# A change to a kernel

A Trainium2 kernel in Tile for eight cores. Each change is traced through the code before it is run; then its result is given, and at the end why.

## The inputs

From the reference program:

~~~python
kernel_name = 'mk_adaln_d1_jaxref_r8_ee359a'
~~~

The reference program's inputs, by name, type and shape, before any split over the cores:

~~~text
L0_attn_x: bfloat16 [4, 256, 512]
L0_attn_Wq: bfloat16 [512, 512]
L0_attn_Wk: bfloat16 [512, 128]
L0_attn_Wv: bfloat16 [512, 128]
L0_attn_Wo: bfloat16 [512, 512]
L0_ffn_w12: bfloat16 [1024, 512]
L0_ffn_b12: bfloat16 [1024]
L0_ffn_w3: bfloat16 [512, 512]
L0_ffn_b3: bfloat16 [512]
L0_c: bfloat16 [4, 512]
L0_wmod: bfloat16 [512, 3072]
~~~

## The kernel

This version passes the check below.

~~~python
import numpy as np
import ml_dtypes
import concourse.bass as bass
from concourse import mybir
from concourse.libnrt import (
    TRN2_NUM_CORES_PER_NODE,
    PhysicalAddress,
    get_dma_mask_from_physical,
    logical_to_physical_core_id,
)
A = mybir.ActivationFunctionType
O = mybir.AluOpType
BF = mybir.dt.bfloat16
F32 = mybir.dt.float32
CORES = ("core_a", "core_b", "hbm")
GROUPS = [list(range(8))]
def input_shard_spec():
    return {
        "L0_attn_x": (("core_a", "core_b"), None, None),
        "L0_ffn_w12": (CORES, None),
        "L0_ffn_w3": (CORES, None),
        "L0_wmod": (None, CORES),
    }
def _consts():
    inv = 1.0 / 10000.0 ** (np.arange(0, 16, 2) / 16.0)
    rot = np.zeros((128, 128), np.float32)
    for j in range(4):
        b = 32 * j
        for r in range(8):
            for a, c in ((r, r), (r + 24, r), (r + 8, r + 8), (r + 16, r + 8),
                         (r + 8, r + 16), (r + 16, r + 16), (r, r + 24), (r + 24, r + 24)):
                rot[b + a, b + c] = 1.0
    perm = np.zeros((2, 128, 256), np.float32)
    rest = np.zeros((2, 128, 256 + 128 + 128), np.float32)
    for h in range(2):
        order = [np.arange(64) + 64 * blk for blk in (h, 1 - h, 3 - h, 2 + h)]
        t0 = np.concatenate(order[:2])
        t1 = np.concatenate(order[2:])
        tok = np.concatenate([t0, t1])
        ang = tok[None, :] * inv[:, None]
        cos, sin = np.cos(ang), np.sin(ang)
        rest[h, :, 0:256] = np.tile(np.concatenate([cos, cos, sin, -sin], 0), (4, 1))
        for k, t in enumerate((t0, t1)):
            perm[h, t - 128 * k, 128 * k + np.arange(128)] = 1.0
            rest[h, :, 256 + 64 * k:320 + 64 * k] = t[:, None] <= t[None, :64]
        rest[h, :, 384:512] = rot
    return perm.astype(ml_dtypes.bfloat16), rest.astype(ml_dtypes.bfloat16)
def kernel(tc, ins, outs):
    E = mybir.EngineType
    with (
        tc.sbuf_pool(name="sb", bufs=1) as sb,
        tc.psum_pool(name="ps", bufs=1) as ps,
        tc.manual_schedule(engines={E.PE, E.Activation, E.DVE, E.Pool, E.SP}),
    ):
        _body(tc, ins, outs, sb, ps)
def _body(tc, ins, outs, sb, ps):
    nc = tc.nc
    E = mybir.EngineType
    pe, dve, act, pool, sp = nc.tensor, nc.vector, nc.scalar, nc.gpsimd, nc.sync
    ins = {k: v[tuple(slice(None) for _ in v.shape)] for k, v in ins.items()}
    x, out = ins["L0_attn_x"], outs[0][:, :, :]
    cperm, crest = _consts()
    cperm = nc.inline_tensor(cperm, name="adaln_perm")
    crest = nc.inline_tensor(crest, name="adaln_rest")
    def T(name, shape, dt=BF, **kw):
        return sb.tile(shape, dt, name=name, **kw)
    def S(name, dt=F32):
        return ps.tile([128, 2, 512 if dt is F32 else 1024], dt, tag="S", bufs=2, name=name)
    def OB(name, shape, dt=F32):
        return ps.tile(list(shape), dt, tag="o", bufs=2, name=name)
    def TB(name, shape, dt=F32):
        return ps.tile(list(shape), dt, tag="t", bufs=2, name=name)
    ones = T("ones", [128, 512])
    onef = T("onef", [128, 1], F32)
    eps = T("eps", [128, 1], F32)
    vz = T("vz", [128, 2, 8, 48])
    oz = T("oz", [128, 48])
    every = T("every", [128, 7, 512])
    ident = T("ident", [128, 128])
    sel = T("sel", [8, 8, 128])
    c16 = T("c16", [16, 128])
    wm = T("wm", [128, 4, 384])
    x01 = T("x01", [128, 2, 512])
    xt = [x01[:, k, :] for k in range(2)]
    pmt = T("pmt", [128, 256])
    cst = T("cst", [128, 512])
    wk = T("wk", [128, 4, 128])
    wv = T("wv", [128, 4, 128])
    wq = [T(f"wq{s}", [128, 4, 256]) for s in range(2)]
    wo = T("wo", [128, 4, 512])
    w12s = T("w12s", [128, 512])
    w3s = T("w3s", [64, 512])
    b12 = T("b12", [1, 1024])
    b3 = T("b3", [1, 512])
    kp = "(c p) f -> p c f"
    wmd = ins["L0_wmod"].rearrange(kp, p=128)
    wqd = ins["L0_attn_Wq"].rearrange(kp, p=128)
    sp.dma_start(out=x01[:], in_=x[0].rearrange("(k p) f -> p k f", p=128))
    sp.dma_start(out=c16[:], in_=ins["L0_c"].rearrange("b (c p) -> (b c) p", p=128))
    sp.dma_start(out=wm[:, 0:2], in_=wmd[:, 0:2])
    sp.dma_start(out=wm[:, 2:4], in_=wmd[:, 2:4])
    pid = sp.partition_id()
    h01 = pid % 2
    sp.dma_start(out=pmt[:], in_=cperm[bass.ds(h01, 1), :, :].rearrange("o p f -> (o p) f"))
    sp.dma_start(out=wq[0][:], in_=wqd[:, :, 0:256])
    act.preload_act_table(A.Silu)
    rope = cst[:, 0:256]
    mask = [cst[:, 256:320], cst[:, 320:384]]
    rotP = cst[:, 384:512]
    perm = [pmt[:, 0:128], pmt[:, 128:256]]
    dve.memset(ones[:], 1.0)
    pool.affine_select(out=ident[:], in_=ones[:, 0:128], pattern=[[-1, 128]], compare_op=O.is_equal,
                       fill=0.0, base=0, channel_multiplier=1)
    pool.memset(eps[:], 1e-5)
    pool.memset(onef[:], 1.0)
    pool.memset(vz[:], 0.0)
    pool.memset(oz[:], 0.0)
    pool.memset(oz[:, 16:32], 1.0)
    pool.tensor_copy(sel[:], ident[0:8, 0:8].unsqueeze(2).to_broadcast([8, 8, 128]))
    early = S("early")
    def warm(n, cols=512):
        for _ in range(n):
            pe.matmul(early[:, 0, 0:cols], ones[:, 0:128], ones[:, 0:cols], start=True, stop=True)
    warm(4)
    sc16 = T("sc16", [16, 128])
    sct = T("sct", [128, 4, 4])
    act.activation(sc16[:], c16[:], A.Silu)
    act.preload_act_table_set("natural_log_exp_and_others")
    act.dma_start(out=wk[:], in_=ins["L0_attn_Wk"].rearrange(kp, p=128))
    pool.memset(every[:], 0.0)
    warm(1)
    warm(1, 192)
    pct = TB("pct", (128, 16), BF)
    pe.transpose(pct[:], sc16[:], ident[0:16, 0:16])
    mv = [T(f"mv{k}", [128, 2], F32) for k in range(3)]
    rs = [T(f"rs{k}", [128, 1], F32) for k in range(3)]
    hn = [T(f"hn{k}", [128, 512]) for k in range(2)]
    def stats(k, srcs):
        st = T(f"st{k}", [128, len(srcs), 6], F32)
        for i, src in enumerate(srcs):
            dve.bn_stats(st[:, i, :], src)
        dve.bn_aggr(mv[k][:], st[:].rearrange("p n s -> p (n s)"))
    def norm_x(k):
        dve.tensor_scalar(hn[k][:], xt[k][:], mv[k][:, 0:1], rs[k][:, 0:1], op0=O.subtract, op1=O.mult)
    stats(0, [xt[0][:]])
    dve.tensor_copy(sct[:], pct[:].rearrange("p (b c) -> p c b", b=4))
    warm(1)
    warm(1, 128)
    pm = TB("pm", (128, 3, 4))
    def pm_mm(k):
        for j in range(3):
            pe.matmul(pm[:, j, :], wm[:, k, 128 * j:128 * (j + 1)], sct[:, k, :], start=k == 0 and j == 0, stop=k == 3,
                      skip_group_check=True)
    pm_mm(0)
    pm_mm(1)
    pm_mm(2)
    pm_mm(3)
    warm(1)
    warm(1, 256)
    wk2 = T("wk2", [128, 4, 8, 2, 16])
    wk5 = wk[:].rearrange("p c (g d) -> p c g d", g=8)
    msend = T("msend", [128, 8, 3], F32)
    st1 = T("st1", [128, 1, 6], F32)
    dve.bn_stats(st1[:, 0, :], xt[1][:])
    for h in range(2):
        dve.tensor_scalar(msend[:].rearrange("p (b h) j -> p b h j", h=2)[:, :, h, :],
                          pm[:].rearrange("p j b -> p b j"), 1.0, None, op0=O.mult)
    dve.bn_aggr(mv[1][:], st1[:].rearrange("p n s -> p (n s)"))
    act.activation(rs[0][:], mv[0][:, 1:2], A.Ln, bias=eps[:, 0:1])
    act.activation(rs[1][:], mv[1][:, 1:2], A.Ln, bias=eps[:, 0:1])
    act.activation(rs[0][:], rs[0][:], A.Exp, scale=-0.5)
    act.activation(rs[1][:], rs[1][:], A.Exp, scale=-0.5)
    norm_x(0)
    norm_x(1)
    dve.tensor_copy(wk2[:], wk5.unsqueeze(3).to_broadcast([128, 4, 8, 2, 16]))
    act.copy(cst[0:1, 0:1], msend[0:1, 0, 0:1])
    sp.dma_start(out=cst[:], in_=crest[bass.ds(h01, 1), :, :].rearrange("o p f -> (o p) f"))
    sp.dma_start(out=wq[1][:], in_=wqd[:, :, 256:512])
    sp.dma_start(out=wv[:], in_=ins["L0_attn_Wv"].rearrange(kp, p=128))
    sp.dma_start(out=w12s[:], in_=ins["L0_ffn_w12"])
    sp.dma_start(out=w3s[:], in_=ins["L0_ffn_w3"])
    wod = ins["L0_attn_Wo"].rearrange("(s a i d) f -> s i a d f", s=2, a=8, i=2, d=16)
    for s in range(2):
        for i in range(2):
            sp.dma_start(out=wo[:, 2 * s + i, :], in_=wod[s, i])
    sp.dma_start(out=b12[:], in_=ins["L0_ffn_b12"].unsqueeze(0))
    sp.dma_start(out=b3[:], in_=ins["L0_ffn_b3"].unsqueeze(0))
    modr = T("modr", [128, 8, 3], F32)
    with tc.collective(replica_groups=GROUPS, shared_outs=[modr[:]], sems=1) as cc:
        (recv,) = cc.sems
        inc = cc.remote_dma_broadcast_einops(modr[:], msend[:], remote_sem=recv, rearrange="R p S f -> S p R f")
        cc.wait_inc(recv, inc, acquire=[modr[:]])
    mod = modr[:].rearrange("p r j -> p (r j)")
    sa, ca, ga, sb_, cb, gb = (mod[:, 4 * i:4 * i + 4] for i in range(6))
    wq2 = T("wq2", [128, 4, 2, 4, 4, 2, 16])
    wq6 = [w[:].rearrange("p c (j i d) -> p c i j d", j=4, i=4) for w in wq]
    wkd = wk2[:].rearrange("p c (s j) a d -> p c s (j a d)", s=2)
    wqd_ = wq2[:].rearrange("p c s i j a d -> p c s i (j a d)")
    def dupq(eng, c, s):
        eng.tensor_copy(wq2[:, c, s], wq6[s][:, c].unsqueeze(3).to_broadcast([128, 4, 4, 2, 16]))
    phT = [OB("phT", (128, 2, 256), BF) for _ in range(2)]
    phf = [phT[f // 2][:, f % 2, :] for f in range(4)]
    for k in range(2):
        for f in range(4):
            pe.transpose(phf[f][:, 128 * k:128 * (k + 1)], hn[k][:, 128 * f:128 * (f + 1)], perm[k])
        warm(1, 256)
    warm(1, 256)
    ca1 = T("ca1", [128, 4], F32)
    hT = T("hT", [128, 4, 256])
    dve.tensor_scalar(ca1[:], ca, 1.0, None, op0=O.add)
    cb1 = T("cb1", [128, 4], F32)
    sg = T("sg", [128, 2, 4], F32)
    ab = T("ab", [128, 2, 4], F32)
    gc = T("gc", [128, 8])
    gT = T("gT", [8, 128])
    gbc = []
    gab = mod.rearrange("p (k f) -> p k f", f=4)[:, 2:6:3, :]
    def mod_h(eng, f):
        if eng is act:
            act.activation(hT[:, f, :], phf[f], A.Identity, scale=ca1[:, f:f + 1], bias=sa[:, f:f + 1])
        else:
            dve.tensor_scalar(hT[:, f, :], phf[f], ca1[:, f:f + 1], sa[:, f:f + 1], op0=O.mult, op1=O.add)
    def gate_rows(n, where):
        pg = where("pg", (128, 512))
        for f in range(4):
            pe.matmul(pg[:, 128 * f:128 * (f + 1)], sel[:, 4 * n + f, :], gT[:], start=True, stop=True)
        g = T(f"gbc{n}", [128, 512])
        gbc.append(g)
        return lambda eng: (eng.copy if eng is act else eng.tensor_copy)(g[:], pg[:])
    mod_h(dve, 0)
    mod_h(act, 2)
    mod_h(dve, 1)
    mod_h(act, 3)
    dve.tensor_scalar(sg[:], gab, 0.0, 0.5, op0=O.is_ge, op1=O.subtract)
    dupq(pool, 1, 0)
    dupq(dve, 0, 0)
    dve.tensor_tensor(ab[:], gab, sg[:], op=O.mult)
    dupq(dve, 2, 0)
    dve.scalar_tensor_tensor(gc[:].rearrange("p (k f) -> p k f", k=2), ab[:], 0.125, sg[:], op0=O.max, op1=O.mult)
    dupq(pool, 3, 0)
    pool.tensor_scalar(cb1[:], cb, 1.0, None, op0=O.add)
    kcs = T("kcs", [128, 2, 256])
    krT = T("krT", [128, 2, 256])
    qT = [T(f"qT{s}", [128, 4, 128]) for s in range(2)]
    qown = hT[:].rearrange("p c (k t) -> p c k t", k=2)[:, :, :, 0:64]
    rq = rope.rearrange("p (k t) -> p k t", k=2)[:, :, 0:64].unsqueeze(1).to_broadcast([128, 2, 2, 64])
    pk = [None, None]
    pq = [[None, None], [None, None]]
    forder = (0, 2, 1, 3)
    zorder = (0, 1, 2, 3)
    def k_mm(s):
        pk[s] = OB("pk", (128, 256))
        for n, c in enumerate(forder):
            pe.matmul(pk[s][:], wkd[:, c, s], hT[:, c, :], start=n == 0, stop=n == 3)
    def k_rope(s):
        dve.tensor_tensor(kcs[:, s, :], pk[s][:], rope, op=O.mult)
    def k_rot(s):
        pr = OB("pr", (128, 256))
        pe.matmul(pr[:], rotP, kcs[:, s, :], start=True, stop=True)
        if s:
            dve.tensor_copy(krT[:, s, :], pr[:])
        else:
            act.copy(krT[:, s, :], pr[:])
    def q_mm(s, b, ap):
        for i in range(2):
            for n, c in enumerate(forder):
                pe.matmul(ap[:, 128 * i:128 * i + 128].rearrange("p (k t) -> p k t", k=2), wqd_[:, c, s, 2 * b + i],
                          qown[:, c], start=n == 0, stop=n == 3)
        pq[s][b] = ap
    def q_rope(s, b):
        dve.tensor_tensor(qT[s][:, 2 * b:2 * b + 2, :].rearrange("p i (k t) -> p i k t", k=2),
                          pq[s][b].rearrange("p (i k t) -> p i k t", i=2, k=2), rq, op=O.mult)
    k_mm(0)
    k_rope(0)
    pqa = S("pqa")
    q_mm(0, 0, pqa[:, 0, 0:256])
    q_rope(0, 0)
    q_mm(0, 1, early[:, 1, 0:256])
    q_rope(0, 1)
    k_rot(0)
    pgt = TB("pgt", (8, 128), BF)
    pe.transpose(pgt[:], gc[:], ident[:])
    dve.tensor_scalar(gT[:], pgt[:], 4.0, None, op0=O.mult)
    k_mm(1)
    dupq(dve, 2, 1)
    dupq(dve, 3, 1)
    k_rope(1)
    gdram = nc.dram_tensor("gate_row", (512,), BF)[:]
    sp.dma_start(out=gdram.rearrange("(f p) -> f p", f=4), in_=gT[4:8, :])
    gbc1 = (T("gbc1", [128, 512]))
    sp.dma_start(out=gbc1[:], in_=gdram.unsqueeze(0).to_broadcast([128, 512]))
    et = {}
    oT = T("oT", [128, 2, 256])
    lnl = T("lnl", [128, 2, 256], F32)
    def scores0(u):
        s, j0 = divmod(2 * u, 4)
        t0 = S("t0")
        for d in range(2):
            j = j0 + d
            r = slice(32 * j, 32 * j + 32)
            pe.matmul(t0[:, d, :], krT[r, s, 0:128], qT[s][r], start=True, stop=True, tile_position=(32 * j, 0))
        e0 = T("e0", [128, 8, 128], bufs=4)
        act.activation(e0[:].rearrange("p (d i) t -> p d (i t)", d=2), t0[:], A.Exp, scale=0.25)
        et[u] = [e0]
    def scores1(u):
        s, j0 = divmod(2 * u, 4)
        t1 = [TB("t1", (128, 256)) for _ in range(2)]
        for d in range(2):
            j = j0 + d
            r = slice(32 * j, 32 * j + 32)
            pe.matmul(t1[d][:], krT[r, s, 128:256], qT[s][r, :, 64:128], start=True, stop=True,
                      tile_position=(32 * j, 0))
        e1 = T("e1", [128, 8, 64], bufs=4)
        for d in range(2):
            act.activation(e1[:, 4 * d:4 * d + 4, :].rearrange("p i t -> p (i t)"), t1[d][:], A.Exp, scale=0.25)
        et[u].append(e1)
    def mask0(u, eng=dve):
        e0 = et[u][0]
        eng.tensor_tensor(e0[:, :, 0:64], e0[:, :, 0:64], mask[0].unsqueeze(1).to_broadcast([128, 8, 64]), op=O.mult)
    def mask1(u, eng=dve):
        e1 = et[u][1]
        eng.tensor_tensor(e1[:], e1[:], mask[1].unsqueeze(1).to_broadcast([128, 8, 64]), op=O.mult)
    def pvs(s, kts=(0, 1), ws=(0, 1)):
        for kt in kts:
            for w in ws:
                for hh in range(2):
                    z = slice(16 - 16 * hh, 48 - 16 * hh)
                    for j in range(4):
                        ek = et[2 * s + j // 2][kt]
                        o = oL[s][w][32 * j:32 * j + 32, :].rearrange("p (i q) -> p i q", i=2)
                        i0 = 4 * (j % 2) + 2 * hh
                        lhsT = oz[:, z] if w else vz[:, kt, 4 * s + j, z]
                        pe.matmul(o[:, :, 64:128] if kt else o, lhsT, ek[:, i0:i0 + 2, :],
                                  start=kt == 0 and hh == 0 and (s == 1 or w == 0), stop=kt == 1 and hh == 1,
                                  tile_position=(0, 32 * j), skip_group_check=True)
    def log_sum(s):
        act.activation(lnl[:, s, :], oL[s][1], A.Ln)
    def norm(s):
        rl = T("rl", [128, 256], F32, bufs=2)
        for i in range(2):
            c = slice(128 * i, 128 * i + 128)
            act.activation(rl[:, c], lnl[:, s, c], A.Exp, scale=-1.0)
            dve.tensor_tensor(oT[:, s, c], oL[s][0][:, c], rl[:, c], op=O.mult)
    def check_sq(s):
        act.activation(sq[:, s, :], lnl[:, s, :], A.Square)
    def check_exp(s):
        act.activation(sq[:, s, :], sq[:, s, :], A.Exp, scale=0.022, accum_out=okc[:, s:s + 1])
    wog = T("wog", [128, 4, 512])
    w3g = T("w3g", [128, 4, 512])
    bcol = T("bcol", [128, 8], F32)
    b3g = T("b3g", [1, 512])
    for c in range(2):
        dupq(pool, c, 1)
    scores0(0)
    scores1(0)
    pq1 = [OB("pq1", (128, 256)), None]
    q_mm(1, 0, pq1[0][:])
    q_rope(1, 0)
    k_rot(1)
    scores0(1)
    mask0(0, pool)
    pq1[1] = S("pq1")
    q_mm(1, 1, pq1[1][:, 0, 0:256])
    q_rope(1, 1)
    scores1(1)
    mask1(0, pool)
    gate_rows(0, OB)(dve)
    scores0(2)
    pv = OB("pv", (128, 2, 128))
    for k in range(2):
        for c in range(4):
            pe.matmul(pv[:, k, :], hT[:, c, 128 * k:128 * (k + 1)], wv[:, c, :], start=c == 0, stop=c == 3)
    scores1(2)
    scores0(3)
    mask0(1)
    mask1(1)
    dve.tensor_copy(vz[:, :, :, 16:32], pv[:].rearrange("p k (g d) -> p k g d", g=8))
    mask0(2)
    pw = OB("pw", (128, 768), BF)
    for c in range(4):
        pe.transpose(pw[:, 128 * c:128 * (c + 1)], w12s[:, 128 * c:128 * (c + 1)], ident[:])
    for c in range(4):
        pe.transpose(pw[:, 512 + 64 * c:512 + 64 * (c + 1)], w3s[:, 128 * c:128 * (c + 1)], ident[0:64, 0:64])
    for c in range(2):
        pool.tensor_tensor(wog[:, c, :], wo[:, c, :], gbc[0][:], op=O.mult)
    wsend = T("wsend", [128, 768])
    dve.tensor_copy(wsend[:], pw[:])
    wall = T("wall", [128, 8, 768])
    with tc.collective(replica_groups=GROUPS, shared_outs=[wall[:]], sems=1) as cc:
        (recv,) = cc.sems
        inc = cc.remote_dma_broadcast_einops(wall[:], wsend[:], remote_sem=recv, repeat="R p f -> S p R f")
        cc.wait_inc(recv, inc, acquire=[wall[:]])
    w12T = wall[:, :, 0:512].rearrange("p r (c m) -> p r c m", c=4)
    w3T = wall[:, :, 512:768].rearrange("p r (c n) -> p r c n", c=4)
    for c in range(2, 3):
        pool.tensor_tensor(wog[:, c, :], wo[:, c, :], gbc[0][:], op=O.mult)
    def w3_gate(eng, c):
        eng.tensor_tensor(w3g[:, c, :].rearrange("p (r n) -> p r n", r=8), w3T[:, :, c, :],
                          gbc1[:].rearrange("p (r n) -> p r n", r=8), op=O.mult)
    for c in range(3):
        w3_gate(pool, c)
    oLt = [OB("oL", (128, 2, 256)) for _ in range(2)]
    oL = [[oLt[0][:, 0, :], oLt[0][:, 1, :]], [oLt[1][:, 0, :], S("l1")[:, 0, 0:256]]]
    mask1(2)
    scores1(3)
    pvs(0)
    px = [TB("px", (128, 256)) for _ in range(2)]
    def x_mm(px):
        for b in range(2):
            pe.matmul(px[b][0:64, :], perm[0][:, 0:64], xt[0][:, 256 * b:256 * (b + 1)], start=True, stop=False,
                      skip_group_check=True)
            pe.matmul(px[b][64:128, :], perm[1][:, 0:64], xt[1][:, 256 * b:256 * (b + 1)], start=True, stop=False,
                      skip_group_check=True)
    def wo_mm(px, c, stop=False, bs=(0, 1)):
        for b in bs:
            pe.matmul(px[b][:], oT[:, c // 2, 128 * (c % 2):128 * (c % 2) + 128], wog[:, c, 256 * b:256 * (b + 1)],
                      start=False, stop=stop, skip_group_check=True)
    okc = T("okc", [128, 2], F32)
    bad = T("bad", [1, 1], mybir.dt.int32)
    sq = T("sq", [128, 2, 256], F32)
    pc = []
    def check_sum():
        pc.append(OB("pc", (1, 1)))
        for s in range(2):
            pe.matmul(pc[0][:], okc[:, s:s + 1], onef[:], start=s == 0, stop=s == 1)
    def check_flag():
        dve.tensor_scalar(bad[:], pc[0][:], 3.7e32, 0.0, op0=O.is_le, op1=O.is_equal)
        return nc.values_load(bad[0:1, 0:1], engines=[E.PE, E.Activation, E.DVE], min_val=0, max_val=1)
    mask0(3)
    mask1(3)
    dve.tensor_tensor(wog[:, 3, :], wo[:, 3, :], gbc[0][:], op=O.mult)
    dve.tensor_tensor(b3g[:], b3[:], gbc1[0:1, :], op=O.mult)
    pvs(1, (0,))
    log_sum(0)
    pvs(1, (1,), (1,))
    norm(0)
    check_sq(0)
    log_sum(1)
    pvs(1, (1,), (0,))
    x_mm(px)
    wo_mm(px, 0)
    wo_mm(px, 1)
    norm(1)
    check_exp(0)
    check_sq(1)
    check_exp(1)
    for b in range(2):
        wo_mm(px, 2, bs=(b,))
        wo_mm(px, 3, True, bs=(b,))
    def safe_attention():
        pmx = TB("pmx", (128, 128), BF)
        nm = T("nm", [128, 256], F32)
        pe.transpose(pmx[:], cst[:, 256:384], ident[:])
        dve.memset(nm[0:64, 128:256], -1e30)
        dve.memset(nm[64:128, 0:128], 0.0)
        dve.tensor_scalar(nm[0:64, 0:128], pmx[0:64, :], 1.0, 1e30, op0=O.subtract, op1=O.mult)
        dve.tensor_scalar(nm[64:128, 128:256], pmx[64:128, :], 1.0, 1e30, op0=O.subtract, op1=O.mult)
        on = T("on", [128, 2, 2, 4, 2, 16])
        for h in range(32):
            s, j, hh, ii = h // 16, h // 4 % 4, h // 2 % 2, h % 2
            r = slice(32 * j, 32 * j + 32)
            p = S("psafe")
            pe.matmul(p[:, 0, 0:256], qT[s][r, h % 4, :], krT[r, s, :], start=True, stop=True,
                      tile_position=(32 * j, 0))
            sm = T("sm", [128, 256], F32, bufs=2)
            mx = T("mx", [128, 1], F32, bufs=2)
            ls = T("ls", [128, 1], F32, bufs=2)
            es = T("es", [128, 256], bufs=2)
            eT = T("eT", [128, 2, 128], bufs=2)
            dve.tensor_tensor(sm[:], p[:, 0, 0:256], nm[:], op=O.add)
            dve.reduce_max(mx[:], sm[:], axis=mybir.AxisListType.X)
            dve.tensor_scalar(mx[:], mx[:], -0.25, None, op0=O.mult)
            act.activation(es[:], sm[:], A.Exp, scale=0.25, bias=mx[:, 0:1], accum_out=ls[:])
            pT = TB("pT", (128, 2, 128), BF)
            for kt in range(2):
                pe.transpose(pT[:, kt, :], es[:, 128 * kt:128 * kt + 128], ident[:])
            dve.tensor_copy(eT[:], pT[:])
            po = OB("po", (128, 16))
            for kt in range(2):
                pe.matmul(po[:], eT[:, kt, :], vz[:, kt, 4 * s + j, 16:32], start=kt == 0, stop=kt == 1)
            dve.reciprocal(ls[:], ls[:])
            dve.tensor_scalar(on[:, s, ii, j, hh, :], po[:], ls[:, 0:1], None, op0=O.mult)
        for s in range(2):
            for ii in range(2):
                pT = TB("pT", (128, 2, 128), BF)
                pe.transpose(pT[:, 0, :], on[:, s, ii].rearrange("p j h d -> p (j h d)"), ident[:])
                dve.tensor_copy(oT[:, s, 128 * ii:128 * ii + 128], pT[:, 0, :])
    res = T("res", [128, 512])
    def rest(px, guarded):
        pz0 = S("pz")
        pz1 = S("pz")
        pz = [[(p[:, 0, 128 * i:128 * i + 128], i == 0) for i in range(2)] for p in (pz0, pz1)]
        def warm2(n, cols=512):
            for _ in range(n):
                pe.matmul(pz0[:, 0, 0:cols], ones[:, 0:128], ones[:, 0:cols], start=True, stop=True)
        warm2(1)
        flag = None
        if guarded:
            check_sum()
            pb = OB("pb", (128, 16), BF)
            for r in range(8):
                pe.transpose(pb[:, 2 * r:2 * r + 1], b12[0:1, 128 * r:128 * (r + 1)], ident[0:1, 0:1])
        warm2(4)
        h2 = T("h2", [128, 512])
        stats(2, [px[b][:] for b in range(2)])
        nm2 = T("nm2", [128, 1], F32)
        act.activation(rs[2][:], mv[2][:, 1:2], A.Ln, bias=eps[:, 0:1])
        act.activation(rs[2][:], rs[2][:], A.Exp, scale=-0.5)
        h2T = T("h2T", [128, 4, 128])
        if guarded:
            flag = check_flag()
            dve.tensor_copy(bcol[:], pb[:, 0:16:2])
        dve.scalar_tensor_tensor(nm2[:], mv[2][:, 0:1], -1.0, rs[2][:], op0=O.mult, op1=O.mult)
        dve.tensor_scalar(h2[:, 0:256], px[0][:], mv[2][:, 0:1], rs[2][:, 0:1], op0=O.subtract, op1=O.mult)
        act.activation(h2[:, 256:512], px[1][:], A.Identity, scale=rs[2][:, 0:1], bias=nm2[:, 0:1])
        act.preload_act_table(A.Silu)
        ph2 = [OB("ph2", (128, 2, 128), BF) for _ in range(2)]
        pf2 = [ph2[f // 2][:, f % 2, :] for f in range(4)]
        def z_mm(u, cs, halves=(0, 1)):
            for c in cs:
                for i in halves:
                    pe.matmul(pz[u][i][0], w12T[:, u + 4 * i, c, :], h2T[:, c, :], start=c == 0 and pz[u][i][1],
                              stop=c == 3, skip_group_check=True)
        for f in range(4):
            pe.transpose(pf2[f], h2[:, 128 * f:128 * (f + 1)], ident[:])
        for b in range(2):
            pe.matmul(px[b][:], ones[0:1, 0:128], b3g[:, 256 * b:256 * b + 256], start=False, stop=False,
                      skip_group_check=True)
        for f in zorder:
            if f == 9:
                act.activation(h2T[:, f, :], pf2[f], A.Identity, scale=cb1[:, f:f + 1], bias=sb_[:, f:f + 1])
            else:
                dve.tensor_scalar(h2T[:, f, :], pf2[f], cb1[:, f:f + 1], sb_[:, f:f + 1], op0=O.mult, op1=O.add)
        if guarded:
            w3_gate(dve, 3)
        x4T = T("x4T", [128, 4, 128])
        def x4(u, mid=lambda: None):
            sil = T("sil", [128, 128], F32, bufs=2)
            act.activation(sil[:], pz[u][0][0], A.Silu, bias=bcol[:, u:u + 1])
            mid()
            dve.scalar_tensor_tensor(x4T[:, u, :], pz[u][1][0], bcol[:, u + 4:u + 5], sil[:], op0=O.add,
                                     op1=O.mult)
        def w3_mm(u):
            for b in range(2):
                pe.matmul(px[b][:], x4T[:, u, :], w3g[:, u, 256 * b:256 * b + 256], start=False, stop=u == 3,
                          skip_group_check=True)
        for c in range(2):
            z_mm(0, (c,))
            z_mm(1, (c,))
        z_mm(0, (2, 3))
        x4(0)
        z_mm(1, (2, 3))
        x4(1)
        pa = OB("pz", (128, 256))
        pz.append([(pa[:, 0:128], True), (pa[:, 128:256], False)])
        z_mm(2, range(4))
        x4(2)
        pz.append([(OB("pz", (128, 256))[:, 0:128], True), (S("pz")[:, 0, 0:128], True)])
        z_mm(3, range(4), (0,))
        x4(3, lambda: z_mm(3, range(4), (1,)))
        for u in range(4):
            w3_mm(u)
        dve.tensor_copy(res[:, 0:256], px[0][:])
        act.copy(res[:, 256:512], px[1][:])
        return flag
    flag = rest(px, True)
    with tc.If(flag > 0):
        safe_attention()
        px = [TB("px", (128, 256)) for _ in range(2)]
        x_mm(px)
        for c in range(4):
            wo_mm(px, c, c == 3)
        rest(px, False)
    pieces = [slice(0, 16), slice(16, 32), slice(32, 64), slice(64, 96), slice(96, 128)]
    with tc.collective(replica_groups=GROUPS, shared_outs=[every[:]], sems=len(pieces)) as cc:
        recv = cc.sems
        for arm in tc.SwitchCoreId([E.Pool], n=2 * TRN2_NUM_CORES_PER_NODE):
            rank = arm.logical % 8
            root = logical_to_physical_core_id(arm.logical - rank, arm.node_id_4, trn_type="TRN2")
            if rank:
                pa = PhysicalAddress.from_phys(root)
                mask_e = get_dma_mask_from_physical(arm.pa.phys, root)
                for n, p in enumerate(pieces):
                    cc.remote_dma(every[p, rank - 1, :], res[p, :], remote_sem=recv[n], pid=pa.pnc,
                                  routing_id=pa.rid, dma_engine_mask=mask_e)
            else:
                cc.wait_entry_barrier(synchronizes=[])
                total = 0
                for r in range(1, 8):
                    src = logical_to_physical_core_id(arm.logical + r, arm.node_id_4, trn_type="TRN2")
                    total += bin(get_dma_mask_from_physical(src, root)).count("1")
                for n, p in enumerate(pieces):
                    cc.wait_inc(recv[n], total, acquire=[every[p]])
    act.dma_start(out=out[0, 0:64, :], in_=res[0:64, :])
    act.dma_start(out=out[0, 192:256, :], in_=res[64:128, :])
    def store(eng, odd, p):
        row = p.start + (64 if odd else (128 if p.start >= 64 else 0))
        eng.dma_start(out=out[0 if odd else 1:4, row:row + p.stop - p.start, :].rearrange("b p f -> p b f"),
                      in_=every[p, 0 if odd else 1:7:2, :])
    store(sp, True, pieces[0])
    store(sp, True, pieces[1])
    store(pool, False, slice(0, 32))
    store(sp, True, pieces[2])
    store(pool, False, pieces[2])
    store(act, True, pieces[3])
    store(pool, False, pieces[3])
    store(sp, True, pieces[4])
    store(act, False, pieces[4])
~~~

## The check

Each version is built for the chip and then run in the instruction-level simulator with its race detector on. The run must end, and the outputs must be finite and agree with the reference within bounds. A version can fail by a data race, a semaphore race, a deadlock, NaN or inf, wrong values, a read of memory that it has not written, or a refusal by the build. The simulator fills memory that was never written with NaN and refuses most reads of bytes that still belong to an earlier tile. Tile gives a tile its slot at its first write; tiles of one tag take their slots in the order in which the code first writes them, while other ready work may be reordered; a deadlock over slots is found when the kernel is built.

## Change 1, to the kernel above

~~~diff
--- before.py
+++ after.py
@@ -99,6 +99,7 @@
     sp.dma_start(out=c16[:], in_=ins["L0_c"].rearrange("b (c p) -> (b c) p", p=128))
     sp.dma_start(out=wm[:, 0:2], in_=wmd[:, 0:2])
     sp.dma_start(out=wm[:, 2:4], in_=wmd[:, 2:4])
+    sp.dma_start(out=wk[:], in_=ins["L0_attn_Wk"].rearrange(kp, p=128))
     pid = sp.partition_id()
     h01 = pid % 2
     sp.dma_start(out=pmt[:], in_=cperm[bass.ds(h01, 1), :, :].rearrange("o p f -> (o p) f"))
@@ -116,7 +117,6 @@
     pool.memset(vz[:], 0.0)
     pool.memset(oz[:], 0.0)
     pool.memset(oz[:, 16:32], 1.0)
-    pool.tensor_copy(sel[:], ident[0:8, 0:8].unsqueeze(2).to_broadcast([8, 8, 128]))
     early = S("early")
     def warm(n, cols=512):
         for _ in range(n):
@@ -126,8 +126,6 @@
     sct = T("sct", [128, 4, 4])
     act.activation(sc16[:], c16[:], A.Silu)
     act.preload_act_table_set("natural_log_exp_and_others")
-    act.dma_start(out=wk[:], in_=ins["L0_attn_Wk"].rearrange(kp, p=128))
-    pool.memset(every[:], 0.0)
     warm(1)
     warm(1, 192)
     pct = TB("pct", (128, 16), BF)
@@ -140,9 +138,10 @@
         for i, src in enumerate(srcs):
             dve.bn_stats(st[:, i, :], src)
         dve.bn_aggr(mv[k][:], st[:].rearrange("p n s -> p (n s)"))
-    def norm_x(k):
-        dve.tensor_scalar(hn[k][:], xt[k][:], mv[k][:, 0:1], rs[k][:, 0:1], op0=O.subtract, op1=O.mult)
-    stats(0, [xt[0][:]])
+    def norm_x(eng, k, c):
+        eng.tensor_scalar(hn[k][:, c], xt[k][:, c], mv[k][:, 0:1], rs[k][:, 0:1], op0=O.subtract, op1=O.mult)
+    st = T("st", [128, 2, 6], F32)
+    dve.bn_stats(st[:, 0, :], xt[0][:])
     dve.tensor_copy(sct[:], pct[:].rearrange("p (b c) -> p c b", b=4))
     warm(1)
     warm(1, 128)
@@ -160,18 +159,20 @@
     wk2 = T("wk2", [128, 4, 8, 2, 16])
     wk5 = wk[:].rearrange("p c (g d) -> p c g d", g=8)
     msend = T("msend", [128, 8, 3], F32)
-    st1 = T("st1", [128, 1, 6], F32)
-    dve.bn_stats(st1[:, 0, :], xt[1][:])
+    dve.bn_stats(st[:, 1, :], xt[1][:])
+    for k in range(2):
+        dve.bn_aggr(mv[k][:], st[:, k, :])
     for h in range(2):
-        dve.tensor_scalar(msend[:].rearrange("p (b h) j -> p b h j", h=2)[:, :, h, :],
-                          pm[:].rearrange("p j b -> p b j"), 1.0, None, op0=O.mult)
-    dve.bn_aggr(mv[1][:], st1[:].rearrange("p n s -> p (n s)"))
+        dve.tensor_copy(msend[:].rearrange("p (b h) j -> p b h j", h=2)[:, :, h, :],
+                        pm[:].rearrange("p j b -> p b j"))
     act.activation(rs[0][:], mv[0][:, 1:2], A.Ln, bias=eps[:, 0:1])
     act.activation(rs[1][:], mv[1][:, 1:2], A.Ln, bias=eps[:, 0:1])
     act.activation(rs[0][:], rs[0][:], A.Exp, scale=-0.5)
     act.activation(rs[1][:], rs[1][:], A.Exp, scale=-0.5)
-    norm_x(0)
-    norm_x(1)
+    norm_x(dve, 0, slice(0, 512))
+    norm_x(pool, 1, slice(256, 512))
+    norm_x(dve, 1, slice(0, 256))
+    pool.tensor_copy(sel[:], ident[0:8, 0:8].unsqueeze(2).to_broadcast([8, 8, 128]))
     dve.tensor_copy(wk2[:], wk5.unsqueeze(3).to_broadcast([128, 4, 8, 2, 16]))
     act.copy(cst[0:1, 0:1], msend[0:1, 0, 0:1])
     sp.dma_start(out=cst[:], in_=crest[bass.ds(h01, 1), :, :].rearrange("o p f -> (o p) f"))
~~~

### Trace

1. The hunks, in order.
- a) `wk` is loaded by `sp.dma_start`, fifth on that queue, ahead of `pmt`.
- b) The copy into `sel` leaves its early place on `pool`.
- c) The `wk` load leaves `act`, and `pool.memset(every[:], 0.0)` is deleted.
- d) `norm_x` takes an engine and a column slice. One `st` [128,2,6] F32 takes the place of `st0` and `st1`.
- e) Both `bn_aggr` calls follow the second `bn_stats`. `msend` is filled by `tensor_copy` from `pm` (PSUM, tag `t`). `hn[1]` is split between `pool` (columns 256 to 511) and `dve` (0 to 255). The copy into `sel` lands after the `pool` part.

2. Hunk a. Does anything read `wk` before the moved load? The first reader is `dve.tensor_copy(wk2[:], wk5.unsqueeze(3)...)`, which stands after it in the code. The tile, its name and its 128 x 4 x 128 shape are unchanged, with `bufs=1`. The Trainium skill's page on DMA says that a completion semaphore's full count is what shows landed data. The reader's wait on that DMA is generated from the tile dependency, whichever queue issues it. The load has no input produced on chip, so placing it ahead of `pmt` only delays `pmt`, which is needed at the transposes into `phT`. This closes.

3. Hunk b. `sel` is read in `gate_rows`: `pe.matmul(pg[...], sel[:, 4 * n + f, :], gT[:], ...)`, called as `gate_rows(0, OB)(dve)`. For n = 0 the indices are 0 to 3 of 8. The new copy stands before that call, and its source `ident` comes from the `affine_select` on `pool`. All eight partitions read are 0 to 7, written by the same core's share. Writer precedes reader, and the dependency is tracked. This closes.

4. Hunk d, statistics. `stats(0, ...)` formerly wrote `st0` and `mv[0]`. Now `bn_stats(st[:, 0, :], xt[0])` and `bn_stats(st[:, 1, :], xt[1])` each write six values. For k = 0, `bn_aggr(mv[0][:], st[:, 0, :])` sees [128,6]. For k = 1 it sees `st[:, 1, :]`, again [128,6]. The old operand `p (n s)` with n = 1 was also [128,6]. Both aggregates precede the `Ln` activations reading `mv[k][:, 1:2]`. Does `stats(2, ...)` collide by name? It creates `st2`, not `st`. This closes.

5. Hunk e, `msend`. For h = 0 the destination is [128,4,3], ranks 0, 2, 4, 6; for h = 1 it is ranks 1, 3, 5, 7. The source `pm` as `p b j` is [128,4,3]. A multiply by 1.0 and a copy give the same F32 values. One PSUM input and an SBUF output are legal for VectorE. All 24 columns get written before the broadcast reads them. The tag `t` order `pct`, `pm` is unchanged, and `pm` is last read here before later `t` tiles take its slot.

6. Hunk e, the split. `norm_x(dve, 0, slice(0, 512))` writes all of `hn[0]`. For k = 1, columns 256 to 511 are written by `pool` and 0 to 255 by `dve`: 512 in all, disjoint. Is the operand legal on `pool`? `xt[1]`, `mv[1]`, `rs[1]` and `hn[1]` are all SBUF, so the page's ban on GpSimd in PSUM is not touched. The two [P,1] scalars are both F32. The transposes read `hn[k][:, 128 * f:128 * (f + 1)]`: f = 0, 1 wait on `dve`, f = 2, 3 on `pool`. Shared-port contention costs time only. This closes.

7. Hunk c, the deletion. Who now writes `every` before it is read? The name occurs in `every = T("every", [128, 7, 512])`, in the final collective and in `store`. In the switch arm, `if rank:` issues `cc.remote_dma(every[p, rank - 1, :], res[p, :], ...)`, with `pid=pa.pnc` taken from `root`. So rank 1 writes slot 0 of rank 0's memory, rank 4 writes slot 3 of it, and rank 7 writes slot 6 of it. No destination is the sender's own `every`, and no destination is any rank from 1 to 7.

8. Are the reads confined to the root? `store(sp, True, pieces[0])` and the eight calls after it stand after the `with` block, outside `for arm in tc.SwitchCoreId(...)`. Every core runs them. On rank 0, `cc.wait_inc(recv[n], total, acquire=[every[p]])` covers all five pieces, which span partitions 0 to 128, and slots 0 to 6 have arrived. On rank 3, the arm only sends, and then `in_=every[p, 0 if odd else 1:7:2, :]` is read: slots 0, 2, 4, 6 for odd stores, 1, 3, 5 for even ones.

9. Could some other write cover those bytes on rank 3? `shared_outs=[every[:]]` declares the buffer as remotely written, and no printed line makes it store anything locally. `every` is a `bufs=1` tile with its own name, 7 x 512 x 2 = 7168 bytes per partition, and no other tile's data is meant to be there. In the version before, the deleted memset filled all 7168 bytes with zeros on all eight cores, so the same stores read zeros on ranks 1 to 7. Now they read bytes never written. The simulator holds NaN there, and the DMA carries it to `out[1:4]` rows and `out[0]` rows of those ranks.

10. Does the deletion also remove an ordering? The memset's local write preceded the peers' sends. The root arm still calls `wait_entry_barrier`, and no earlier access to `every` remains to be ordered. No race follows from this.

11. The forecast. Hunks a, b, d and e close on preserved writers and shapes. The certain fault is step 8: on seven of eight cores the closing stores read `every`, whose only local writer was the deleted memset. It holds on every schedule. NaN in those cores' outputs is its consequence, so the unwritten read ranks first. The remaining doubt is whether the check looks at the outputs of ranks 1 to 7.

Verdict before the run: it reads memory that it has not written, or goes out of bounds (chance of passing: 12 in 100).

### Result

The version read memory that it had not written, or went out of bounds.

~~~text
concourse.bass_interp.WorkerFailure: Worker process crashed during simulation: 3 (exit code 1), 5 (exit code 1), 6 (exit code 1), 7 (exit code 1), 8 (exit code 1)
Worker 3 raised RuntimeError: Attempt to read data for sbuf tensor every_107 (id: 11) accessed memory that's uninitialized
(The other workers' errors are in this exception's `raised`, and on stderr.)
~~~

## Trying a fix

Step 8 found this fault. `every_107` in the message is the tile `every`, read by the closing `store` calls on every core, while only rank 0 receives pieces. Workers 3, 5, 6, 7 and 8 are listed as crashed; only worker 3's error is printed. The deleted `pool.memset(every[:], 0.0)` was the local writer.

~~~diff
--- before.py
+++ after.py
@@ -127,4 +127,5 @@
     act.activation(sc16[:], c16[:], A.Silu)
     act.preload_act_table_set("natural_log_exp_and_others")
+    pool.memset(every[:], 0.0)
     warm(1)
     warm(1, 192)
~~~

The memset returns to its old place in the `pool` order, so all 7168 bytes per partition are written on all eight cores before the stores, and before the final collective as in the passing version. No tile is added, so space is unchanged. `pool` now runs it before its half of `hn[1]` and the copy into `sel`; both are ordered by their dependencies. The remaining risk is a second fault in the moved `wk` load or the split, which the crash could have hidden. Chance of passing: 90 in 100.

The patched version passed the check.

The run confirms that `pool.memset(every[:], 0.0)` closes the unwritten read and that no further fault shows in the simulator; the patched version was not run on a chip. The patch cures the fault and gives up one part of the change, the deletion. It is not quite in its "old place in the `pool` order": the memset formerly followed the copy into `sel` and now precedes it. The moved `wk` load and the `hn[1]` split passed only together.

## Why change 1 failed

The rule that decides the case is the check's: a `dma_start` that reads SBUF memory that the version has not written fails, whatever the value is used for. Before the change the memset defined the whole buffer on every core, including those whose arm only sends. The repair makes the closing stores defined, but on those cores they put zeros into `out`, not a result. On a chip the root's data would be complete either way; the other cores would store leftover bytes in place of zeros, so harm there is likely nil.

The trace in hindsight. Steps 7 to 9 decided it. Two statements are false. Step 2 says the moved load "only delays `pmt`"; `wq[0]` and the later `sp` loads are queued behind it too. Step 9 says that "the DMA carries it", the NaN, to `out`, and step 11 repeats this as NaN in those cores' outputs; the simulator refused the read, so no NaN was stored. The doubt in step 11, whether the outputs of ranks 1 to 7 are examined, did not matter, since the read itself stops the worker. How worker numbers map to ranks is not shown. The patched version passed with the other hunks in place, which agrees with the trace's closing of them.

To carry over. When a clearing memset of a gather buffer is removed, list for each core who writes the buffer and whether its later readers run on all cores; the peers' sends fill the buffer only on the core that they address, while reads after the join run on all of them.
